# A change to a kernel

A Trainium2 kernel in raw Bass. Each change is traced through the code before it is run; then its result is given, and at the end why.

## The inputs

From the reference program:

~~~python
kernel_name = 'mk_gps_d2_gnn_r32_fb1e00'
~~~

The reference program's inputs, by name, type and shape:

~~~text
x: float32 [625, 512]
src: int32 [10000]
dst: int32 [10000]
L0_gnn_t0: float32 [1]
L0_gnn_mw1_0: float32 [512, 1024]
L0_gnn_mb1_0: float32 [1024]
L0_gnn_mlg_0: float32 [1024]
L0_gnn_mlb_0: float32 [1024]
L0_gnn_mw2_0: float32 [1024, 512]
L0_gnn_mb2_0: float32 [512]
L0_gnn_t1: float32 [1]
L0_gnn_mw1_1: float32 [512, 1024]
L0_gnn_mb1_1: float32 [1024]
L0_gnn_mlg_1: float32 [1024]
L0_gnn_mlb_1: float32 [1024]
L0_gnn_mw2_1: float32 [1024, 512]
L0_gnn_mb2_1: float32 [512]
L0_gnn_t2: float32 [1]
L0_gnn_mw1_2: float32 [512, 1024]
L0_gnn_mb1_2: float32 [1024]
L0_gnn_mlg_2: float32 [1024]
L0_gnn_mlb_2: float32 [1024]
L0_gnn_mw2_2: float32 [1024, 512]
L0_gnn_mb2_2: float32 [512]
L0_gnn_lng_1: float32 [512]
L0_gnn_lnb_1: float32 [512]
L0_gnn_lng_2: float32 [512]
L0_gnn_lnb_2: float32 [512]
L0_gnn_cw: float32 [1536, 512]
L0_gnn_cb: float32 [512]
L0_mix_qkv_w: float32 [512, 1536]
L0_mix_qkv_b: float32 [1536]
L0_mix_ln_g: float32 [512]
L0_mix_ln_b: float32 [512]
L0_mix_out_w: float32 [512, 512]
L0_mix_out_b: float32 [512]
L0_ffn_Wg: float32 [512, 8]
L0_ffn_W1: float32 [8, 512, 64]
L0_ffn_b1: float32 [8, 64]
L0_ffn_W2: float32 [8, 64, 512]
L0_ffn_b2: float32 [8, 512]
L1_gnn_W_e: float32 [8, 512, 64]
L1_gnn_W_r: float32 [8, 512, 64]
L1_gnn_a: float32 [8, 320]
L1_mix_W_qkv: float32 [1536, 512]
L1_mix_b_qkv: float32 [1536]
L1_mix_W_out: float32 [512, 512]
L1_mix_b_out: float32 [512]
L1_ffn_Wg: float32 [512, 8]
L1_ffn_bg: float32 [8]
L1_ffn_W1: float32 [8, 512, 64]
L1_ffn_b1: float32 [8, 64]
L1_ffn_W2: float32 [8, 64, 512]
L1_ffn_b2: float32 [8, 512]
L1_ffn_Ws1: float32 [512, 64]
L1_ffn_bs1: float32 [64]
L1_ffn_Ws2: float32 [64, 512]
L1_ffn_bs2: float32 [512]
~~~

## The kernel

This version passes the check below. Parts that the changes do not touch are left out, as marked.

~~~python
from contextlib import ExitStack
import concourse.bass as bass
from concourse import mybir
F32 = mybir.dt.float32
F16 = mybir.dt.float16
F32R = mybir.dt.float32r
I32 = mybir.dt.int32
U32 = mybir.dt.uint32
ALU = mybir.AluOpType
ACT = mybir.ActivationFunctionType
AX_X = mybir.AxisListType.X
RMAX = bass.bass_isa.ReduceOp.max
N, E, D = 625, 10000, 512
P = 125
NT = N // P
ET = E // P
KC = D // 128
HID = 2 * D
HC = HID // 128
H, HD = 8, 64
LAYERS = 3
ONE_HOTS = 8
TURNS = ET // 2
GATHERS = 4
SCORES = 8
HX = HD + 2
# ... lines 27 to 29 left out
HALF = 2 * ((N + 3) // 4)
# ... lines 31 to 45 left out
WIDE = 96
WP = D + WIDE
HW = 4 * WIDE
ROWS = [("mb1_0", HID), ("mb1_1", HID), ("mb1_2", HID), ("mb2_0", D), ("mb2_1", D), ("mb2_2", D),
        ("lng_1", D), ("lnb_1", D), ("lng_2", D), ("lnb_2", D), ("qkv_b", 3 * D), ("out_b", D),
        ("cb", D), ("f0_b1", D), ("v_b", D), ("b_out", D), ("f1_b", WX), ("a_abs", D),
        ("a_src", D), ("a_dst", D), ("a_dif", D), ("t", LAYERS)]
COLS = [("mlg_0", HC), ("mlb_0", HC), ("mlg_1", HC), ("mlb_1", HC), ("mlg_2", HC), ("mlb_2", HC),
        ("ln_g", KC), ("ln_b", KC), ("q_b", KC), ("k_b", KC), ("a_prd", KC), ("a_difT", KC)]
def offsets(parts):
    at, out = 0, {}
    for name, n in parts:
        out[name] = (at, n)
        at += n
# ... lines 60 to 74 stand in the diff
    jobs = [(("xnT", 0, i), "act") for i in range(NT)]
    jobs += [((name, i), "dve") for name in ("qk", "v") for i in range(NT)]
    for l in range(LAYERS):
        for j in range(KC):
            jobs += [(("den", l, j), "dve"), (("num", l, j), "dve")]
        if l == 0:
            jobs += [(("kv",), "dve")] + [(("u", l, i), "dve") for i in range(EARLY)]
            jobs += lagged(lambda i: [(("qfT", i), "act")], lambda i: [(("mo", i), "dve")],
                           lambda i: [(("moT", i), "act")], lambda i: [(("mw", i), "dve")])
        jobs += lagged(lambda i: [(("u", l, i), "dve")] if l or i >= EARLY else [],
                       lambda i: [(("gT", l, i), "act")],
                       lambda i: [(("y", l, i), "dve")])
        jobs += [(("yT", l, i), "act") for i in range(NT)]
        jobs += lagged(lambda i: [(("cw", l, i), "dve")], lambda i: [],
                       lambda i: [(("xnT", 1, i), "act")] if l + 1 == LAYERS else [])
# ... lines 90 to 98 stand in the diff
            if e in turns:
                jobs += [((name, turns.index(e)) if name != "ctx" else (name,), who)]
    for g in range(NT * H + LAG):
        if g < NT * H:
            jobs += [(("pair", g // H, g % H), "dve")]
        if g >= LAG:
            i, h = divmod(g - LAG, H)
            jobs += [(("exT", i, h), "act")]
    jobs += [(("xnT", 3, i), "act") for i in range(NT)]
    jobs += [(("f1", i), "dve") for i in range(NT)]
    jobs += lagged(lambda i: [(("f1T", i), "act")], lambda i: [(("f1o", i), "dve")])
    return jobs
# ... lines 111 to 117 left out
class PsumRing:
    SLOTS = 4
    def __init__(self, ps, filled, emptied):
        self.ps, self.filled_sem, self.emptied_sem = ps, filled, emptied
        self.psum = [ps[:, 1024 * s:1024 * (s + 1)] for s in range(self.SLOTS)]
        self.place, self.nth, count = {}, [], {"act": 0, "dve": 0}
        self.banks, self.before, last = [], [], {}
        for k, (name, who) in enumerate(psum_jobs()):
# ... lines 126 to 141 left out
    def claim(self, pe, name):
        for k in sorted(self.before[self.place[name]]):
            who, n = self.nth[k]
            pe.wait_ge(self.emptied_sem[who], n)
        return self.slot(name)
    def filled(self, last_matmul):
        last_matmul.then_inc(self.filled_sem, 1)
    def wait_filled(self, eng, name):
        eng.wait_ge(self.filled_sem, self.place[name] + 1)
        return self.slot(name)
    def emptied(self, last_read, name):
        last_read.then_inc(self.emptied_sem[self.nth[self.place[name]][0]], 1)
    def wait_emptied(self, eng, name):
        who, n = self.nth[self.place[name]]
        eng.wait_ge(self.emptied_sem[who], n)
# ... lines 157 to 159 left out
    def did(self, ins):
        ins.then_inc(self.sem, 1)
        self.n += 1
        return self.n
    def wait(self, n=None):
        self.eng.wait_ge(self.sem, self.n if n is None else n)
def build_gps(nc, a, out):
    with ExitStack() as ctx:
        with nc.sbuf_tensor("arena", [128, ARENA], F32) as arena:
            pass
        rounded = {}
        for at, end, name in ((0, 13824, None), (13824, 18944, "ex_low"), (18944, 29184, None),
                              (29184, 34304, "high_0"), (34304, 39424, "high_1"),
                              (39424, ARENA, None)):
            rounded[name] = ctx.enter_context(
                nc.sbuf_tensor(name or f"beneath_{at}", [128, end - at], F32R))
        def sb(name, shape, dt=F32):
            return ctx.enter_context(nc.sbuf_tensor(name, shape, dt))
        signals = {}
        def sig(name):
            if name not in signals:
                signals[name] = ctx.enter_context(nc.semaphore(name))
            return signals[name]
        ps = ctx.enter_context(nc.psum_tensor("ps", [128, 4096], F32))
        ring = PsumRing(ps, sig("psum_filled"), {"act": sig("scalar_emptied"),
                                                 "dve": sig("vector_emptied")})
# ... lines 186 to 199 left out
        small = sb("small", [128, 64 * 16])
        xn = sb("xn", [P, NT, D])
        xnT = sb("xnT", [128, KC, N])
        fill = sb("fill", [128, 200])
        prdx = sb("prdx", [128, 3, H])
        def view(at, *shape, parts=128):
            n = 1
            for s in shape:
                n *= s
            v = arena[0:parts, at:at + n]
            if len(shape) == 2:
                v = v.rearrange("p (a b) -> p a b", a=shape[0])
            if len(shape) == 3:
                v = v.rearrange("p (a b c) -> p a b c", a=shape[0], b=shape[1])
            return v
# ... lines 215 to 223 left out
        def row(name, parts=P, lo=0, n=None):
            at, full = ROW_AT[name]
            n = n or full
            return a["rows"][at + lo:at + lo + n].partition_broadcast(parts)
# ... lines 228 to 281 left out
        f0b2 = view(4480, D)
        f0b1r = view(12800, D, parts=P)
        fh = view(13824, NT, D, parts=P)
        fg1 = view(16384, NT, D, parts=P)
# ... lines 286 to 300 stand in the diff
        edge_iota = view(35600, 320, parts=P).bitcast(F16)[:, 0:N]
        minus_ident = view(35920, 64, parts=P).bitcast(F16)[:, 0:P]
        edge_srcf = view(36050, ET, parts=P)
        edge_dstf = view(36130, ET, parts=P)
        edge_iota32 = view(23040, N, parts=P)
        sc = view(9700, SCORES, H)
        wqkv1 = view(25700, KC, 3 * D)
        ek = view(31844, KC, N)
        kn = view(25700, NT, D, parts=P)
        qT = view(0, KC, N)
        v1 = xn[:, :, :]
        wo1 = view(5500, KC, D)
        ctxb = view(2500, KC, 128)
        oT = xnT
# ... lines 315 to 321 left out
        S = view(34300, SCORED, N, parts=P)
# ... lines 323 to 365 left out
        def _(sp):
            def load(dst, src, name):
                sp.dma_start(dst, src).then_inc(sig(name), 16)
# ... lines 369 to 383 left out
            sp.wait_ge(sig("fill_ready"), 1)
# ... lines 385 to 400 left out
            ring.wait_emptied(sp, ("v", NT - 1))
# ... lines 402 to 404 left out
            ring.wait_emptied(sp, ("mw", NT - 1))
# ... lines 406 to 408 left out
            for l in range(1, LAYERS):
                ring.wait_emptied(sp, ("u", l - 1, NT - 1))
                load(w1, w(f"mw1_{l}"), "w1_loaded")
                load(b1r, row(f"mb1_{l}"), "b1_loaded")
                if l > 1:
                    sp.wait_ge(sig("xl_ready"), NT * (l - 1))
                load(lngr, row(f"lng_{l}"), "lng_loaded")
                load(lnbr, row(f"lnb_{l}"), "lng_loaded")
                ring.wait_emptied(sp, ("y", l - 1, NT - 1))
                load(w2, w(f"mw2_{l}"), "w2_loaded")
                load(b2r, row(f"mb2_{l}"), "b2_loaded")
                ring.wait_emptied(sp, ("cw", l - 1, NT - 1))
                load(cw, w("cw")[:, KC * l:KC * (l + 1), :], "cw_loaded")
            ring.wait_emptied(sp, ("u", LAYERS - 1, NT - 1))
            load(f0w1, w("f0_w1"), "f0_loaded")
            ring.wait_emptied(sp, ("num", LAYERS - 1, KC - 1))
            load(f0b1r, row("f0_b1"), "f0_loaded")
            ring.wait_emptied(sp, ("y", LAYERS - 1, NT - 1))
            load(f0w2, w("f0_w2"), "f0_loaded")
# ... lines 428 to 435 stand in the diff
            for i in range(NT):
                sp.wait_ge(sig("hr_copied"), i + 1)
# ... lines 438 to 443 stand in the diff
                return slice(DT // QUARTERS * q, DT // QUARTERS * (q + 1))
            def first_pairs(q):
                load(pt[0][:, quarter(q)], pairs_by_src[0][0:128, quarter(q)], f"first_{q}")
            def first_stage(q):
                load(stage[:, quarter(q)], pairs_by_src[1][0:128, quarter(q)], f"first_{q}")
            ring.wait_emptied(sp, ("oT", KC - 1))
            sp.wait_ge(sig("scattered_0"), 16 * TURNS)
            first_pairs(0)
            first_pairs(1)
            sp.wait_ge(sig("scattered_1"), 16 * TURNS)
# ... lines 454 to 458 left out
            for i in range(1, NT):
                if i == 2:
                    ring.wait_emptied(sp, ("y1", NT - 1))
                if i >= 3:
                    ring.wait_emptied(sp, ("pair", i - 3, H - 1))
                rows = slice(P * i, P * i + 128)
                load(pt[i % 3], pairs_by_src[0][rows, :], f"pairs_loaded_{i % 3}")
                for b in range(2):
                    sp.wait_ge(sig("merged"), H * (i - 1) + 4 * (b + 1))
                    half = slice(DT // 2 * b, DT // 2 * (b + 1))
                    load(stage[:, half], pairs_by_src[1][rows, half], f"stage_loaded_{b}")
            sp.wait_ge(sig("merged"), NT * H)
# ... lines 471 to 474 left out
            for i in range(NT):
                ring.wait_emptied(sp, ("f1o", i))
                load(out[P * i:P * i + 112, :], x[0:112, i, :], "out_stored")
                load(out[P * i + 112:P * (i + 1), :], x[112:P, i, :], "out_stored")
            sp.wait_ge(sig("out_stored"), 32 * NT)
        @block.gpsimd
        def _(pool):
# ... lines 482 to 528 left out
            for i in range(NT):
# ... lines 530 to 534 left out
                pool.tensor_tensor(o, o, b, ALU.mult).then_inc(sig("kf_ready"), 1)
# ... lines 536 to 538 left out
                if l + 1 < LAYERS:
                    largest_exponent(l + 1)
                    leave_exm_low(l + 1)
            rsqrt_ln(2 * NT)
# ... lines 543 to 549 stand in the diff
                                   .rearrange("p (h e) -> p h e", h=H),
                                   ALU.subtract).then_inc(sig("hr_low_ready"), 1)
            pool.wait_ge(sig("table_stored"), 32 * NT)
            pool.wait_ge(sig("pairs_filled"), 16 * 2 * (NP // 128))
# ... lines 554 to 559 left out
            def scatter(g, n):
                t = 2 * g + n
                pool.wait_ge(sig("product_scored" if n else "gather_scored"), g + 1)
                if g:
                    pool.wait_ge(sig(f"scattered_{n}"), 16 * g)
                pool.indirect_dma_start(
                    out=pairs[n], out_offset=bass.IndirectOffsetOnAxis(
# ... lines 567 to 573 stand in the diff
            for g in range(TURNS):
                scatter(g, 0)
                if g + GATHERS < TURNS:
                    gather(g + GATHERS)
                scatter(g, 1)
            for g in range(NT * H + LAG + SUM_LAG + STATS_LAG):
                i, h = divmod(g, H)
                if i < NT:
# ... lines 582 to 587 left out
                    pool.tensor_tensor(Sg, Sg, counts[:, i, 0:N].bitcast(F32),
                                       ALU.mult).then_inc(sig("pair_weighted"), 1)
# ... lines 590 to 600 left out
        def _(pe):
            mm = pe.matmul
            def turn(name, src_of, widths, at_of=None):
                slot = ring.claim(pe, name)
                for k, n in enumerate(widths):
                    at = at_of(k)
                    src = src_of(k)
                    rows = src.shape[0]
                    last = pe.transpose(slot[0:n, at:at + rows], src, ident[0:rows, 0:rows])
                ring.filled(last)
            def product(slot, m, lhsT_of, rhs_of, ks, n, extra=None):
                for lo in range(0, n, 512):
                    hi = min(lo + 512, n)
                    for k in range(ks):
                        last = mm(slot[0:m, lo:hi], lhsT_of(k), rhs_of(k)[:, lo:hi],
                                  start=(k == 0), stop=(k == ks - 1))
                return last
            def halves_product(slot, m, lhsT_of, rhs_of, ks, n):
                at, cut = across_banks(n).start, n // 2
                for lo, hi in ((0, cut), (cut, n)):
                    for k in range(ks):
                        last = mm(slot[0:m, at + lo:at + hi], lhsT_of(k), rhs_of(k)[:, lo:hi],
                                  start=(k == 0), stop=(k == ks - 1))
                return last
            def nodes(t, i):
                return lambda k: t[:, k, P * i:P * (i + 1)]
# ... lines 627 to 632 left out
            for n, (lo, hi) in enumerate(CHUNKS):
# ... lines 634 to 641 left out
                with pe.Fori(lo, hi) as it:
                    for k in range(ONE_HOTS):
# ... lines 644 to 648 left out
                        for i in range(NT):
                            last = mm(ps[0:P, 512 * i:512 * i + HALF],
# ... lines 651 to 653 left out
                        last.then_inc(sig("one_hots_used"), 1)
# ... lines 655 to 657 left out
            for i in range(NT):
                ring.wait_emptied(pe, ("xnT", 0, i))
# ... lines 660 to 666 left out
            def keys_with_values():
# ... lines 668 to 670 left out
                for h in range(H):
                    at = head_at(h)
                    for i in range(NT):
                        v0 = (HD + 1) * (H * i + h)
                        last = mm(slot[:, at:at + WIDE], kf[:, i, 128 * h:128 * (h + 1)],
# ... lines 676 to 678 left out
            def mix0():
# ... lines 680 to 683 left out
                def attend(i):
# ... lines 685 to 687 left out
                    for h in range(H):
                        at = head_at(h)
                        last = mm(slot[0:P, at:at + WIDE], qfT[:, i % 2, P * h:P * (h + 1)],
# ... lines 691 to 703 left out
            for l in range(LAYERS):
# ... lines 705 to 708 left out
                for j in range(KC):
                    for n, (name, low) in enumerate((("den", ex_low), ("num", exm_low))):
                        slot = ring.claim(pe, (name, l, j))
                        for b in range(2):
                            for part in (high[l][:, n], low):
                                for i in range(NT):
                                    last = mm(slot[:, 512 * b:512 * b + HALF],
# ... lines 716 to 724 left out
                def widen(i):
                    slot = ring.claim(pe, ("u", l, i))
                    for k in range(KC):
                        if i == 0:
                            pe.wait_ge(sig("hT_ready"), KC * l + k + 1)
                        for lo in range(0, HID, 512):
                            last = mm(slot[0:P, lo:lo + 512], nodes(hT, i)(k),
# ... lines 732 to 763 left out
            for i in range(NT):
                slot = ring.claim(pe, ("f0", i))
                ring.wait_emptied(pe, ("xnT", 1, i))
                ring.filled(halves_product(slot, P, nodes(xnT, i), lambda k: f0w1[:, k, :], KC, WP))
# ... lines 768 to 771 left out
            def out_f0(i):
                slot = ring.claim(pe, ("f0o", i))
                ring.wait_emptied(pe, ("f0T", i))
                for k in range(KC):
                    mm(slot[0:P, 0:D], fT[:, i % 2, P * k:P * (k + 1)], f0w2[:, k, :],
# ... lines 777 to 787 stand in the diff
                if e:
                    pe.wait_ge(sig("hotsT_ready"), e)
                for i in range(NT):
                    last = mm(turned[0:P, 128 * i:128 * i + P],
                              edge_hots[e % 2][:, 1, P * i:P * (i + 1)],
                              minus_ident, start=True, stop=True)
                last.then_inc(sig("edge_turned"), 1)
            def edge_product(e):
# ... lines 796 to 799 left out
                for part in (hr_high, hr_low):
                    for i in range(NT):
                        last = mm(product_at[0:P, at:at + D], hotsT[e % 2][:, i, :],
# ... lines 803 to 808 stand in the diff
                    slot, 128, lambda k: wqkv1[:, k, lo + 128 * j:lo + 128 * (j + 1)],
                    lambda k: xnT[:, k, :], KC, N))
            def value(i):
                slot = ring.claim(pe, ("v1", i))
                ring.filled(product(slot, P, nodes(xnT, i), lambda k: wqkv1[:, k, 2 * D:], KC, D))
            def key_turned(j):
                pe.wait_ge(sig("ek_ready"), j + 1)
                turn(("kn", j), lambda k: ek[:, j, P * k:P * (k + 1)], [P] * NT, lambda k: 128 * k)
            def context():
                slot = ring.claim(pe, ("ctx",))
                ring.wait_emptied(pe, ("kn", KC - 1))
                ring.wait_emptied(pe, ("v1", NT - 1))
                for j in range(KC):
                    for i in range(NT):
                        last = mm(slot[:, 128 * j:128 * (j + 1)], kn[:, i, 128 * j:128 * (j + 1)],
                                  v1[:, i, 128 * j:128 * (j + 1)], start=(i == 0),
                                  stop=(i == NT - 1), skip_group_check=True)
                ring.filled(last)
            def attended(j):
                ring.wait_emptied(pe, ("ctx",))
                slot = ring.claim(pe, ("oT", j))
                ring.filled(halves_product(slot, 128, lambda k: ctxb[:, j, :],
                                           lambda k: qT[:, j, :], 1, N))
            def mix1_project(i):
                ring.wait_emptied(pe, ("oT", KC - 1))
# ... lines 834 to 842 stand in the diff
                if e + 1 < TURNS:
# ... lines 844 to 849 stand in the diff
                    key_or_query("qT", 0, QUERIES.index(e))
                if e in VALUES:
                    value(VALUES.index(e))
                if e in KEYS_TURNED:
                    key_turned(KEYS_TURNED.index(e))
                if e == CONTEXT:
                    context()
                if e in ATTENDED:
# ... lines 858 to 863 stand in the diff
            pe.wait_ge(sig("gather_scored"), TURNS)
            pe.wait_ge(sig("product_scored"), TURNS)
            ring.wait_emptied(pe, ("rT", H - 1))
            sums = ring.psum[3]
            for g in range(NT * H + LAG + TURNED_LAG):
                i, h = divmod(g, H)
                if i < NT:
                    slot = ring.claim(pe, ("pair", i, h))
                    ring.filled(halves_product(slot, P, lambda k: lhsx[:, h, P * i:P * (i + 1)],
                                               lambda k: rhsx[:, h, :], 1, N))
# ... lines 874 to 879 left out
                if 0 <= i < NT:
# ... lines 881 to 886 left out
                    for k in range(NT):
                        v0 = (HD + 1) * (H * k + h)
                        last = mm(sums[0:P, at:at + WIDE],
# ... lines 890 to 892 left out
                    last.then_inc(sig("head_summed"), 1)
# ... lines 894 to 896 left out
            for i in range(NT):
                slot = ring.claim(pe, ("f1", i))
                ring.wait_emptied(pe, ("xnT", 3, i))
# ... lines 900 to 915 left out
        def _(act):
# ... lines 917 to 954 left out
            def copy_counts(n):
# ... lines 956 to 958 left out
                act.activation(raw, ps[0:P, 0:512 * NT].rearrange("p (i n) -> p i n", i=NT)
                               [:, :, 0:HALF], ACT.Copy).then_inc(sig("raw_copied"), 1)
# ... lines 961 to 1022 left out
            def mo_turned(i):
# ... lines 1024 to 1026 left out
                for k in range(KC):
                    last = act.activation(moT[:, i % 2, P * k:P * (k + 1)],
# ... lines 1029 to 1033 left out
            for l in range(LAYERS):
                for i in range(NT):
                    slot = ring.wait_filled(act, ("gT", l, i))
                    for k in range(HC):
                        at = four_to_bank(k)
                        last = act.activation(gT[:, k, P * i:P * (i + 1)], slot[:, at:at + P],
# ... lines 1040 to 1058 left out
            for i in range(NT):
                if i >= 2:
                    ring.wait_filled(act, ("f0o", i - 2))
                slot = ring.wait_filled(act, ("f0T", i))
# ... lines 1063 to 1074 stand in the diff
                    act.wait_ge(sig("edge_product"), e - 1)
# ... lines 1076 to 1081 stand in the diff
                                            bias=col(bias, j)), (name, j))
            def k_exponential(j):
                act.wait_ge(sig("kmax_ready"), j + 1)
                act.activation(ek[:, j, :], ek[:, j, :], ACT.Exp, bias=kmax[:, j:j + 1],
                               accum_out=ksum[:, j:j + 1]).then_inc(sig("ek_ready"), 1)
            def k_natural(j):
                ring.wait_emptied(act, ("v1", NT - 1))
                slot = ring.wait_filled(act, ("kn", j))
                ring.emptied(copy(kn[:, :, 128 * j:128 * (j + 1)],
                                  slot[0:P, 0:NT * 128].rearrange("p (i c) -> p i c", i=NT)),
                             ("kn", j))
            def out_turned(j):
                slot = ring.wait_filled(act, ("oT", j))
                ring.emptied(copy(oT[:, j, :], slot[:, across_banks(N)]), ("oT", j))
            def rows_turned(h):
                if h == 0:
                    act.wait_ge(sig("rhsx_terms"), 1)
                slot = ring.wait_filled(act, ("rT", h))
                rows = slot[0:HX, 0:128 * NT].rearrange("p (i n) -> p i n", i=NT)[:, :, 0:P]
                act.activation(rhsx[:, h, :].rearrange("p (i n) -> p i n", i=NT), rows,
                               ACT.Identity, scale=not_last, bias=ident[0:HX, HX - 1:HX])
# ... lines 1103 to 1111 stand in the diff
                    kq_turned("qT", qT, "q_b", QUERIES.index(e - 1))
                if e - 3 in KEYS:
                    k_exponential(KEYS.index(e - 3))
                if e - 1 in KEYS_TURNED:
                    k_natural(KEYS_TURNED.index(e - 1))
                if e - 1 in ATTENDED:
                    out_turned(ATTENDED.index(e - 1))
                if e - 1 in ROWS_TURNED:
                    rows_turned(ROWS_TURNED.index(e - 1))
            for g in range(NT * H + LAG + SUM_LAG):
# ... lines 1122 to 1136 left out
                if 0 <= j < NT and h % 4 == 3:
# ... lines 1138 to 1141 left out
                    for n in range(4):
                        at = 512 * b + WIDE * n
                        last = act.activation(otmp[:, HD * (4 * b + n):HD * (4 * b + n + 1)],
                                              ring.psum[3][0:P, at:at + HD], ACT.Copy,
                                              scale=rden[:, 4 * b + n:4 * b + n + 1])
                    last.then_inc(sig("sums_used"), 1)
# ... lines 1148 to 1161 left out
        def _(v):
            st = Steps(v, sig("vector_step"))
            TT, TS, STT = v.tensor_tensor, v.tensor_scalar, v.scalar_tensor_tensor
# ... lines 1165 to 1203 left out
            TS(neg_dstm, dstm, -1.0, None, ALU.mult).then_inc(sig("hot_terms_ready"), 1)
            TS(neg_dstw, dstw, -1.0, None, ALU.mult).then_inc(sig("hot_terms_ready"), 1)
            def one_hots(k, t):
                TS(one_hot[:, k, 0, :], iota16, srcf[:, t], None, ALU.is_equal)\
                    .then_inc(sig("one_hots_ready"), 1)
                if k % 2 == 0:
                    TS(one_hot[:, k, 1, 0:HALF], iota16[:, 0:HALF], dstm[:, t], dstw[:, t],
                       ALU.is_equal, ALU.mult).then_inc(sig("one_hots_ready"), 1)
# ... lines 1212 to 1224 left out
            def largest_exponent(l):
                st.wait()
                v.reduce_max(zmax[0:P, :], zt, AX_X).then_inc(sig("zmax_ready"), 1)
                v.wait_ge(sig("zall_ready"), l + 1)
                TS(zneg, zall, -1.0, HEADROOM, ALU.mult, ALU.add).then_inc(sig("zneg_ready"), 1)
            def weigh(l, i):
                v.wait_ge(sig("ex_ready"), NT * l + i + 1)
                TT(exm[:, i, :], exm[:, i, :], ex[:, i, :], ALU.mult).then_inc(sig("exm_ready"), 1)
                v.wait_ge(sig("exm_ready"), NT * l + i + 1)
                TT(ex_low[:, i, :], ex[:, i, :], high[l][:, 0, i, :].bitcast(F32),
                   ALU.subtract).then_inc(sig("ex_low_ready"), 1)
            lower, higher = counts[:, :, 0:HALF], counts[:, :, HALF:]
            def unpack(n):
# ... lines 1238 to 1243 left out
                if n == 0:
                    STT(out=lower, in0=higher.bitcast(F32), scalar=-PACK, in1=raw, op0=ALU.mult,
                        op1=ALU.add).then_inc(sig("unpacked"), 1)
# ... lines 1247 to 1251 left out
                last = TT(lower, lower.bitcast(F32), raw, ALU.add)
                last.then_inc(sig("unpacked" if n + 1 < len(CHUNKS) else "counts_ready"), 1)
# ... lines 1254 to 1283 left out
            def squares(i):
                v.wait_ge(sig("squares"), i + 1)
                v.tensor_reduce(nrm2[:, 16 * i:16 * (i + 1)],
                                th[:, i, :].rearrange("p (g e) -> p g e", e=HD),
                                AX_X, ALU.add).then_inc(sig("square_sums"), 1)
# ... lines 1289 to 1301 left out
            def scaled(s, name):
                for i in range(NT):
                    TT(th[:, i, D * s:D * (s + 1)].rearrange("p (g e) -> p g e", e=HD),
                       qk[:, i, D * s:D * (s + 1)].rearrange("p (g e) -> p g e", e=HD),
                       rn[:, 16 * i + H * s:16 * i + H * (s + 1)].unsqueeze(2)
                       .to_broadcast([P, H, HD]), ALU.mult).then_inc(sig(name), 1)
# ... lines 1308 to 1310 left out
            TT(tn, nrm2, rn, ALU.mult).then_inc(sig("norms_ready"), 1)
# ... lines 1312 to 1315 left out
            def aggregate(l, j):
# ... lines 1317 to 1330 left out
                TT(xT[:, j, :], xT[:, j, :], r[:, 0:N], ALU.add).then_inc(sig("hT_ready"), 1)
# ... lines 1332 to 1336 left out
            for i in range(NT):
                v.wait_ge(sig("q_logs"), i + 1)
                TT(q2[:, i, :].rearrange("p (h e) -> p h e", h=H),
                   q2[:, i, :].rearrange("p (h e) -> p h e", h=H),
                   pw[:, i, :].unsqueeze(2).to_broadcast([P, H, HD]),
                   ALU.mult).then_inc(sig("q_powers"), 1)
# ... lines 1343 to 1345 left out
            for i in range(NT):
# ... lines 1347 to 1351 left out
                TT(o, o, b, ALU.mult).then_inc(sig("qf_ready"), 1)
# ... lines 1353 to 1386 left out
            for l in range(LAYERS):
# ... lines 1388 to 1394 left out
                for i in range(NT + 2):
# ... lines 1396 to 1410 left out
                    if j >= 0:
                        if l:
# ... lines 1413 to 1418 left out
                            STT(out=xl[:, j, :], in0=y, scalar=0.0, in1=xl[:, j, :],
                                op0=ALU.max, op1=ALU.add).then_inc(sig("xl_ready"), 1)
# ... lines 1421 to 1466 left out
            def fg_in(i):
                ring.wait_emptied(v, ("f0", i))
                for n, t in ((2, fg1), (0, fg2)):
                    STT(out=t[:, i, :], in0=fh[:, i, :], scalar=p12[:, n, i:i + 1],
                        in1=f0b1r, op0=ALU.mult, op1=ALU.add).then_inc(sig("f0_in"), 1)
            def fg_sum(i):
                v.wait_ge(sig("f0_gelu"), 2 * (i + 1))
                TT(fg1[:, i, :], fg1[:, i, :], fg2[:, i, :], ALU.add).then_inc(sig("fg_ready"), 1)
# ... lines 1475 to 1482 left out
            two_weights("f0_gap", "f0_exp", 1)
            for i in range(2, NT):
                fg_in(i)
# ... lines 1486 to 1528 stand in the diff
                st.did(v.tensor_copy(prdx[HD:HX, n, :],
                                     ident[HD:HX, HX - 1 - n:HX - n].to_broadcast([2, H])))
            TS(not_last, ident[0:HX, HX - 1:HX], -1.0, 1.0, ALU.mult, ALU.add)\
                .then_inc(sig("rhsx_terms"), 1)
            v.wait_ge(sig("edge_iota_ready"), 1)
            st.did(v.tensor_copy(edge_iota, edge_iota32))
# ... lines 1535 to 1543 stand in the diff
                    .then_inc(sig("kmax_ready"), 1)
            def values(i):
                slot = ring.wait_filled(v, ("v1", i))
                ring.emptied(TT(v1[:, i, :], slot[0:P, 0:D], v1r, ALU.add), ("v1", i))
            def context():
# ... lines 1549 to 1552 left out
                slot = ring.wait_filled(v, ("ctx",))
                for j in range(KC):
                    for g in range(2):
                        r = slice(HD * g, HD * (g + 1))
                        last = TS(ctxb[r, j, HD * g:HD * (g + 1)],
# ... lines 1558 to 1560 left out
            def mix1_out(i):
                v.wait_ge(sig("wo1_loaded"), 32)
                slot = ring.wait_filled(v, ("y1", i))
                st.did(TT(x[:, i, :], x[:, i, :], b1or, ALU.add))
                st.wait()
                ring.emptied(TT(x[:, i, :], x[:, i, :], slot[0:P, 0:D], ALU.add), ("y1", i))
            def one_hots_of_edges(e):
# ... lines 1568 to 1570 left out
                st.did(TS(edge_hots[e % 2][:, 0, :], edge_iota, edge_dstf[:, t], None,
                          ALU.is_equal))
                st.wait()
                STT(out=edge_hots[e % 2][:, 1, :], in0=edge_iota, scalar=edge_srcf[:, t],
# ... lines 1575 to 1581 stand in the diff
                if t >= SCORES:
                    v.wait_ge(sig(f"scattered_{n}"), 16 * ((t - SCORES) // 2 + 1))
                v.tensor_reduce(sc[0:P, t % SCORES, :], src.rearrange("p (h e) -> p h e", h=H),
                                AX_X, ALU.add)\
# ... lines 1586 to 1591 stand in the diff
                    one_hots_of_edges(g + 2)
                if g >= 2:
                    v.wait_ge(sig("product_scored"), g - 1)
# ... lines 1595 to 1598 left out
                TT(gd[0:P, k, :], gd[0:P, k, :], gs[0:P, k, :], ALU.subtract)\
# ... lines 1600 to 1686 left out
            def g1_of(i):
# ... lines 1688 to 1697 left out
                STT(out=h3, in0=h3, scalar=0.0, in1=comb.unsqueeze(2).to_broadcast([P, H, HD]),
                    op0=ALU.max, op1=ALU.mult).then_inc(sig("g1_ready"), 1)
# ... lines 1700 to 1758 left out
~~~

## The check

Each version is built for the chip and then run in the instruction-level simulator with its race detector on. The run must end, and the outputs must be finite and agree with the reference within bounds. A version can fail by a data race, a semaphore race, a deadlock, NaN or inf, wrong values, a read of memory that it has not written, or a refusal by the build. The simulator fills memory that was never written with NaN and refuses most reads of bytes that still belong to an earlier tile. The race detector takes semaphore waits and drains, with what follows from them, as order. Queue order serves between TensorE's matmuls and transposes, except in the row-tile case below; on another engine it does not order a compute instruction's write after an earlier compute instruction's read, whatever the distance. It also counts as data races, when nothing orders them, two engines on one PSUM bank and 32-partition quadrant, reads included; two matmuls from different row tiles of one tiling mode into one bank and quadrant; and two Pool instructions in which different Q7 cores both read or both write the same 16 partitions, the cores being counted from each operand's start partition. A wait on an engine's compute instruction covers its earlier compute instructions. Most reads of SBUF or PSUM bytes last written under another tensor's name are refused, padding included.

## Change 1, to the kernel above

~~~diff
--- before.py
+++ after.py
@@ -60,15 +60,16 @@
     return out, at
 ROW_AT, ROW_LEN = offsets(ROWS)
 COL_AT, COL_LEN = offsets(COLS)
-BESIDE_EDGES = ("kT", "qT", "v1", "kn", "ctx", "oT", "y1", "rT")
-KEYS = (1, 3, 5, 7)
-QUERIES = (9, 11, 13, 15)
-VALUES = (16, 18, 19, 21, 23)
-KEYS_TURNED = (24, 25, 26, 27)
-CONTEXT = 29
-ATTENDED = (30, 31, 32, 33)
-ROWS_TURNED = (32, 33, 34, 35, 36, 37, 38, 39)
-PROJECTED = (34, 36, 38, TURNS, TURNS + 1)
+BESIDE_EDGES = ("he", "kT", "qT", "v1", "kn", "ctx", "oT", "y1", "rT")
+HE = (-1, 0, 2, 4, 6)
+KEYS = (7, 9, 11, 13)
+QUERIES = (14, 16, 18, 19)
+VALUES = (21, 23, 24, 26, 28)
+KEYS_TURNED = (29, 30, 31, 32)
+CONTEXT = 34
+ATTENDED = (35, 36, 37, 38)
+ROWS_TURNED = (35, 36, 37, 38, 39, TURNS, TURNS + 1, TURNS + 2)
+PROJECTED = (TURNS, TURNS + 1, TURNS + 2, TURNS + 3, TURNS + 4)
 SCORED = 6
 TURNED = 3
 def psum_jobs():
@@ -90,9 +91,9 @@
     jobs += [(("f0", i), "dve") for i in range(NT)]
     jobs += lagged(lambda i: [(("f0T", i), "act")], lambda i: [(("f0o", i), "dve")],
                    lambda i: [], lambda i: [(("xnT", 2, i), "act")])
-    jobs += [(("hre", i), "dve") for i in range(NT)]
+    jobs += [(("hr", i), "act") for i in range(NT)] + [(("he", 0), "act")]
     for e in range(PROJECTED[-1] + 1):
-        for turns, name, who in ((KEYS, "kT", "act"), (QUERIES, "qT", "act"),
+        for turns, name, who in ((HE, "he", "act"), (KEYS, "kT", "act"), (QUERIES, "qT", "act"),
                                  (VALUES, "v1", "dve"), (KEYS_TURNED, "kn", "act"),
                                  ((CONTEXT,), "ctx", "dve"), (ATTENDED, "oT", "act"),
                                  (ROWS_TURNED, "rT", "act"), (PROJECTED, "y1", "dve")):
@@ -286,15 +287,18 @@
         fg2 = view(18944, NT, D, parts=P)
         fT = view(21504, 2, KC * P)
         wer = view(5000, KC, 2 * D)
-        ar = view(9096, 4, D, parts=P)
+        a_abs = view(9096, D, parts=P)
+        a_ends = view(24100, 3, D)
+        folds = view(0, 4, D)
+        a_abs_wide = folds[:, 3, :]
+        terms = small[:, 128:192].rearrange("p (k n h) -> p k n h", k=KC, n=2)
         hea = view(11144, NT * H * (HD + 1) + WIDE - HD - 1, parts=P)
         hrx = view(36800, NT * H * HX, parts=P).rearrange("p (i h e) -> p i h e", i=NT, h=H)
         hr_high, hr_low = low[:, 0], low[:, 1]
-        tmp = view(18944, 3, D, parts=P)
         gs = view(18944, GATHERS, D)
         gd = view(20992, GATHERS, D)
         difs = [view(23040 + D * n, D, parts=P) for n in range(2)]
-        edge_hots = [view(4220 + N * n, N, parts=P).bitcast(F16)
+        edge_hots = [view(9800 + N * n, N, parts=P).bitcast(F16)
                      .rearrange("p (s n) -> p s n", s=2) for n in range(2)]
         hotsT = [rounded["high_1"][0:P, 40 + N * n:40 + N * (n + 1)]
                  .rearrange("p (i e) -> p i e", i=NT) for n in range(2)]
@@ -428,8 +432,10 @@
             load(f0b2, a["f0_b2"], "f0_loaded")
             ring.wait_emptied(sp, ("cw", LAYERS - 1, NT - 1))
             load(wer, w("w_er"), "gat_loaded")
-            for n, name in enumerate(("a_abs", "a_src", "a_dst", "a_dif")):
-                load(ar[:, n, :], row(name), "gat_loaded")
+            load(a_abs, row("a_abs"), "gat_loaded")
+            for n, name in enumerate(("a_src", "a_dst", "a_dif")):
+                load(a_ends[:, n, :], row(name, 128), "gat_loaded")
+            load(a_abs_wide, row("a_abs", 128), "gat_loaded")
             ring.wait_emptied(sp, ("f0o", NT - 1))
             load(wqkv1, w("w_qkvT"), "mix1_loaded")
             load(v1r, row("v_b"), "mix1_loaded")
@@ -438,6 +444,7 @@
                 t = table[P * i:P * (i + 1), :].rearrange("p (h e) -> p h e", h=H)
                 load(t[0:112], hrx[0:112, i, :, 0:HD], "table_stored")
                 load(t[112:P], hrx[112:P, i, :, 0:HD], "table_stored")
+            ring.wait_emptied(sp, ("he", NT - 1))
             load(wo1, w("w_outT"), "wo1_loaded")
             load(b1or, row("b_out"), "wo1_loaded")
             def quarter(q):
@@ -543,7 +550,7 @@
             pool.iota(edge_iota32, pattern=[[1, N]], base=0, channel_multiplier=0,
                       allow_small_or_imprecise_dtypes=True).then_inc(sig("edge_iota_ready"), 1)
             for i in range(NT):
-                pool.wait_ge(sig("hr_high_ready"), i + 1)
+                ring.wait_emptied(pool, ("hr", i))
                 pool.tensor_tensor(hr_low[:, i, :].rearrange("p (h e) -> p h e", h=H),
                                    hrx[:, i, :, 0:HD],
                                    hr_high[:, i, :].bitcast(F32)
@@ -567,7 +574,6 @@
                         ap=pairi[:, t:t + 1], axis=0),
                     in_=sc[:, t % SCORES, :], in_offset=None
                 ).then_inc(sig(f"scattered_{n}"), 16)
-            pool.wait_ge(sig("tmp_free"), 1)
             pool.wait_ge(sig("spare_loaded"), 32)
             for g in range(GATHERS):
                 gather(g)
@@ -777,11 +783,11 @@
                        start=(k == 0), stop=False)
                 ring.filled(mm(slot[0:P, 0:D], twos[:, :], f0b2, start=False, stop=True))
             lagged(turn_f0, out_f0, lambda i: None, lambda i: turn_xn(2, [i]))
-            pe.wait_ge(sig("gat_loaded"), 80)
-            for i in range(NT):
-                slot = ring.claim(pe, ("hre", i))
+            pe.wait_ge(sig("gat_loaded"), 96)
+            for i in range(NT):
+                slot = ring.claim(pe, ("hr", i))
                 ring.wait_emptied(pe, ("xnT", 2, i))
-                ring.filled(product(slot, P, nodes(xnT, i), lambda k: wer[:, k, :], KC, 2 * D))
+                ring.filled(product(slot, P, nodes(xnT, i), lambda k: wer[:, k, D:2 * D], KC, D))
             turned, product_at = ring.psum[2], ring.psum[3]
             def edge_turn(e):
                 pe.wait_ge(sig("edge_hots_ready"), e + 1)
@@ -803,6 +809,15 @@
                                   part[:, i, :], start=(part is hr_high and i == 0),
                                   stop=(part is hr_low and i == NT - 1))
                 last.then_inc(sig("edge_product"), 1)
+            def sources(i):
+                slot = ring.claim(pe, ("he", i))
+                for k in range(KC):
+                    mm(slot[0:P, 0:D], xnT[:, k, P * i:P * (i + 1)], wer[:, k, 0:D],
+                       start=(k == 0), stop=(k == KC - 1))
+                    last = mm(slot[0:P, D:D + 2 * H], xnT[:, k, P * i:P * (i + 1)],
+                              terms[:, k].rearrange("p n h -> p (n h)"),
+                              start=(k == 0), stop=(k == KC - 1))
+                ring.filled(last)
             def key_or_query(name, lo, j):
                 slot = ring.claim(pe, (name, j))
                 ring.filled(halves_product(
@@ -834,9 +849,10 @@
                 pe.wait_ge(sig("wo1_loaded"), 32)
                 slot = ring.claim(pe, ("y1", i))
                 ring.filled(product(slot, P, nodes(oT, i), lambda k: wo1[:, k, :], KC, D))
-            ring.wait_emptied(pe, ("hre", NT - 1))
-            pe.wait_ge(sig("hrx_ready"), NT)
+            ring.wait_emptied(pe, ("hr", NT - 1))
             edge_turn(0)
+            pe.wait_ge(sig("terms_ready"), KC)
+            sources(0)
             pe.wait_ge(sig("hr_low_ready"), NT)
             pe.wait_ge(sig("mix1_loaded"), 32)
             for e in range(PROJECTED[-1] + 1):
@@ -844,6 +860,8 @@
                     edge_turn(e + 1)
                 if e < TURNS:
                     edge_product(e)
+                if e in HE:
+                    sources(HE.index(e))
                 if e in KEYS:
                     key_or_query("kT", D, KEYS.index(e))
                 if e in QUERIES:
@@ -858,6 +876,7 @@
                     attended(ATTENDED.index(e))
                 if e in ROWS_TURNED:
                     h = ROWS_TURNED.index(e)
+                    ring.wait_emptied(pe, ("he", NT - 1))
                     turn(("rT", h), lambda k: hrx[:, k, h, :], [HX] * NT, lambda k: 128 * k)
                 if e in PROJECTED:
                     mix1_project(PROJECTED.index(e))
@@ -1063,12 +1082,11 @@
                 ring.emptied(copy(fT[:, i % 2, :], slot[:, 0:KC * P]), ("f0T", i))
             xn_turned(2)
             for i in range(NT):
-                slot = ring.wait_filled(act, ("hre", i))
+                slot = ring.wait_filled(act, ("hr", i))
                 act.activation(hrx[:, i, :, 0:HD],
-                               slot[0:P, D:2 * D].rearrange("p (h e) -> p h e", h=H), ACT.Copy)\
+                               slot[0:P, 0:D].rearrange("p (h e) -> p h e", h=H), ACT.Copy)\
                    .then_inc(sig("hr_copied"), 1)
-                act.activation(hr_high[:, i, :], slot[0:P, D:2 * D], ACT.Copy)\
-                   .then_inc(sig("hr_high_ready"), 1)
+                ring.emptied(act.activation(hr_high[:, i, :], slot[0:P, 0:D], ACT.Copy), ("hr", i))
             def edge_turned(e):
                 act.wait_ge(sig("edge_turned"), e + 1)
                 if e >= 2:
@@ -1076,6 +1094,16 @@
                 act.activation(hotsT[e % 2], ring.psum[2][0:P, 0:128 * NT]
                                .rearrange("p (i n) -> p i n", i=NT)[:, :, 0:P], ACT.Copy)\
                    .then_inc(sig("hotsT_ready"), 1)
+            hea4 = hea[:, 0:NT * H * (HD + 1)].rearrange("p (i h e) -> p i h e", i=NT, h=H)
+            def sources(i):
+                if i == 0:
+                    act.wait_ge(sig("hea_ready"), 2)
+                slot = ring.wait_filled(act, ("he", i))
+                act.activation(hea4[:, i, :, 0:HD],
+                               slot[0:P, 0:D].rearrange("p (h e) -> p h e", h=H), ACT.Copy)
+                ring.emptied(act.activation(
+                    hrx[:, i, :, HD:HX],
+                    slot[0:P, D:D + 2 * H].rearrange("p (n h) -> p h n", n=2), ACT.Copy), ("he", i))
             def kq_turned(name, dst, bias, j):
                 slot = ring.wait_filled(act, (name, j))
                 ring.emptied(act.activation(dst[:, j, :], slot[:, across_banks(N)], ACT.Identity,
@@ -1103,9 +1131,11 @@
                 ring.emptied(act.activation(lhsx[:, h, :].rearrange("p (i n) -> p i n", i=NT),
                                             rows, ACT.Identity, scale=prdx_of(0, h),
                                             bias=prdx_of(1, h)), ("rT", h))
-            for e in range(TURNS + 1):
+            for e in range(ROWS_TURNED[-1] + 2):
                 if e < TURNS:
                     edge_turned(e)
+                if e - 1 in HE:
+                    sources(HE.index(e - 1))
                 if e - 1 in KEYS:
                     kq_turned("kT", ek, "k_b", KEYS.index(e - 1))
                 if e - 1 in QUERIES:
@@ -1486,43 +1516,32 @@
                 if i > 2:
                     fg_sum(i - 1)
             fg_sum(NT - 1)
+            v.wait_ge(sig("gat_loaded"), 96)
+            def by_head(t):
+                return t.rearrange("p (h e) -> p h e", h=H)
+            def fold_destinations(k):
+                st.did(TT(folds[:, 0, :], wer[:, k, 0:D], a_ends[:, 1, :], ALU.mult))
+                st.wait()
+                v.tensor_reduce(terms[:, k, 0, :], by_head(folds[:, 0, :]), AX_X, ALU.add)\
+                    .then_inc(sig("folded"), 1)
+                v.wait_ge(sig("folded"), k + 1)
+            def fold_sources(k):
+                st.did(TT(folds[:, 1, :], wer[:, k, 0:D], a_ends[:, 0, :], ALU.mult))
+                st.did(TT(folds[:, 2, :], wer[:, k, D:2 * D], a_ends[:, 2, :], ALU.mult))
+                st.wait()
+                st.did(TT(folds[:, 1, :], folds[:, 1, :], folds[:, 2, :], ALU.subtract))
+                st.wait()
+                v.tensor_reduce(terms[:, k, 1, :], by_head(folds[:, 1, :]), AX_X, ALU.add)\
+                    .then_inc(sig("terms_ready"), 1)
+                v.wait_ge(sig("terms_ready"), k + 1)
             for i in range(NT):
                 add_to_x(("f0o", i), i)
                 ring.wait_emptied(v, ("f0o", i))
                 stats_of_x(i)
                 if i:
                     normed_x(i - 1)
+                    fold_destinations(i - 1)
             normed_x(NT - 1)
-            v.wait_ge(sig("gat_loaded"), 80)
-            flat = hea[:, 0:NT * H * (HD + 1)]
-            hea4 = flat.rearrange("p (i h e) -> p i h e", i=NT, h=H)
-            st.did(v.memset(flat.rearrange("p (g e) -> p g e", e=HD + 1)[:, :, HD:HD + 1], 1.0))
-            st.did(v.memset(hea[:, NT * H * (HD + 1):], 0.0))
-            st.did(TT(ar[:, 3, :], ar[:, 3, :], ar[:, 0, :], ALU.subtract))
-            st.wait()
-            st.did(TS(ar[:, 0, :], ar[:, 0, :], 2.0, None, ALU.mult))
-            st.wait()
-            for i in range(NT):
-                slot = ring.wait_filled(v, ("hre", i))
-                v.wait_ge(sig("hr_high_ready"), i + 1)
-                ring.emptied(v.tensor_copy(hea4[:, i, :, 0:HD],
-                                           slot[0:P, 0:D].rearrange("p (h e) -> p h e", h=H)),
-                             ("hre", i))
-                ring.wait_emptied(v, ("hre", i))
-                he_i, hr_i = hea4[:, i, :, 0:HD], hrx[:, i, :, 0:HD]
-                for n, t in ((2, he_i), (1, he_i), (3, hr_i)):
-                    st.did(TT(tmp[:, n - 1, :].rearrange("p (h e) -> p h e", h=H), t,
-                              ar[:, n, :].rearrange("p (h e) -> p h e", h=H), ALU.mult))
-                st.wait()
-                st.did(v.tensor_reduce(hrx[:, i, :, HD],
-                                       tmp[:, 1, :].rearrange("p (h e) -> p h e", h=H),
-                                       AX_X, ALU.add))
-                st.did(TT(tmp[:, 0, :], tmp[:, 0, :], tmp[:, 2, :], ALU.subtract))
-                st.wait()
-                v.tensor_reduce(hrx[:, i, :, HD + 1],
-                                tmp[:, 0, :].rearrange("p (h e) -> p h e", h=H),
-                                AX_X, ALU.add).then_inc(sig("hrx_ready"), 1)
-                v.wait_ge(sig("hrx_ready"), i + 1)
             v.wait_ge(sig("prdx_loaded"), 16 * 2 * 3)
             st.did(TT(prdx[0:HD, 1, :], prdx[0:HD, 1, :], prdx[0:HD, 2, :], ALU.subtract))
             for n in range(2):
@@ -1535,9 +1554,14 @@
             st.did(v.tensor_copy(edge_srcf, srci[0:P, :]))
             st.did(v.tensor_copy(edge_dstf, dsti[0:P, :]))
             st.did(v.memset(sc, 0.0))
+            flat = hea[:, 0:NT * H * (HD + 1)]
+            v.memset(flat.rearrange("p (g e) -> p g e", e=HD + 1)[:, :, HD:HD + 1], 1.0)\
+                .then_inc(sig("hea_ready"), 1)
+            v.memset(hea[:, NT * H * (HD + 1):], 0.0).then_inc(sig("hea_ready"), 1)
+            st.did(TT(a_ends[:, 2, :], a_ends[:, 2, :], a_abs_wide, ALU.subtract))
+            st.did(TS(a_abs, a_abs, 2.0, None, ALU.mult))
             st.did(TS(minus_ident, ident[0:P, 0:P], -1.0, None, ALU.mult))
             st.wait()
-            v.sem_inc(sig("tmp_free"), 1)
             def k_largest(j):
                 ring.wait_emptied(v, ("kT", j))
                 v.tensor_reduce(kmax[:, j:j + 1], ek[:, j, :], AX_X, ALU.max, negate=True)\
@@ -1575,7 +1599,7 @@
                     in1=edge_hots[e % 2][:, 0, :], op0=ALU.is_equal, op1=ALU.subtract)\
                     .then_inc(sig("edge_hots_ready"), 1)
             def weighted_rise(dst, src, name):
-                STT(out=dst, in0=src, scalar=0.0, in1=ar[:, 0, :], op0=ALU.max,
+                STT(out=dst, in0=src, scalar=0.0, in1=a_abs, op0=ALU.max,
                     op1=ALU.mult).then_inc(sig(name), 1)
             def score(src, g, n):
                 t = 2 * g + n
@@ -1586,6 +1610,8 @@
                     .then_inc(sig("product_scored" if n else "gather_scored"), 1)
             one_hots_of_edges(0)
             one_hots_of_edges(1)
+            for k in range(KC):
+                fold_sources(k)
             for g in range(TURNS):
                 k, dif = g % GATHERS, difs[g % 2]
                 if g + 2 < TURNS:
~~~

### Trace

1. Hunks in order.
- Schedule: new `HE`, later `KEYS`…`PROJECTED`. TURNS = 80 // 2 = 40.
- `psum_jobs`: `hre` (dve) becomes `hr` and `he` (both act).
- Views: `a_abs` 9096–9608, `a_ends` 24100–25636, `folds` 0–2048 with `a_abs_wide` = words 1536–2048, `terms` = `small` 128–192, `edge_hots` 9800–11050. `tmp` and `ar` go.
- SP: six `gat_loaded` loads; `wo1` waits for `("he", NT-1)`.
- Pool: waits for `hr` emptied; `tmp_free` goes.
- PE: `hr` product of width D, `sources`, a new wait before `rT`.
- Act: empties `hr`, gains `sources`, longer loop.
- Vector: `fold_destinations`, `fold_sources`, memsets of `hea`; the old `hre` block goes.

2. Do the ring jobs match the engines' order? PE fills `hr` 0–4, then `he` 0 before the loop, then `he` 1–4 at e = 0, 2, 4, 6. The job list adds `("he", 0)` by hand, and `HE.index(0)` = 1. Act takes `he` 0 at e = 0 (e-1 = -1), `he` 1 at e = 1 and `he` 4 at e = 7, then `kT` 0 at e = 8. These agree.

3. Does the start deadlock? PE does `edge_turn(0)`, which needs one `edge_hots_ready`. Vector makes two edge one-hots and then four `fold_sources`, giving `terms_ready` = 4 = KC. PE then runs `sources(0)`. Act does `edge_turned(0)`, then `sources(0)`, whose `hea_ready` ≥ 2 comes from two memsets ahead of the folds. No cycle in the printed lines.

4. Late turns. `rT` runs at e = 35–42 and `y1` at 40–44. The Act loop is `range(44)`, so its last trip covers e-1 = 42, which is `rT` 7. PE runs 45 trips. The Vector loop that calls `mix1_out` is left out; the old `PROJECTED` already held TURNS and TURNS + 1.

5. Are the folds algebraically right? The old column HD was he·a_dst; HD+1 was he·a_src minus hr·(a_dif − a_abs). `a_ends` holds a_src, a_dst, a_dif. `terms[:, k, 0]` uses index 1 (a_dst). `terms[:, k, 1]` uses index 0 minus the `wer` upper half times index 2, after `a_abs_wide` is subtracted. The doubled `a_abs` is a different buffer, so its scaling does not disturb `a_abs_wide`. The shapes, [128, 512] reduced to [128, 8], match. The values follow if the operands are intact.

6. PSUM of `sources`. Columns 0–511 are one bank and 512–527 the next. The two accumulation groups are interleaved over k, but in separate banks. The Trainium skill's PSUM page says that a `first_mm` clears only its own bank, so neither partial sum is lost. Act reads after `wait_filled` on the last matmul. Closed.

7. `wer` against `wo1` (5500–7548 inside 5000–9096). `wo1` waits for `he` 4 emptied, which follows every PE read. Vector's folds precede through `terms_ready`. Closed by `ring.wait_emptied(sp, ("he", NT - 1))`.

8. Removal of `tmp_free`. Gathers write 18944–23040, where `fg2` and `fT` were. `table_stored` follows `hr_copied`, which follows PE's `hr`, which is behind the f0 turns and `f0o`. `fg_sum` reached PE through `fg_ready`. The removed wait guarded `tmp`, which is gone. Closed.

9. `edge_hots` 9800–11050 against `sc` 9700–9764, `a_abs` up to 9608 and `hea` from 11144: disjoint. Their first writes follow `gat_loaded` ≥ 96, which is six loads of 16.

10. `rT` reads `hrx` columns HD and HD+1, written by Act's second copy of each `he`. The new PE wait on `he` 4 emptied covers all five, and the emptied `hr` wait covers columns 0–63. Both are met before e = 35.

11. Who owns words 0–2048 when `a_abs_wide` is loaded? SP's sequence is: `f0w1` after the last `u`; `f0w2` and `f0b2` after the last `y`; then `ring.wait_emptied(sp, ("cw", LAYERS - 1, NT - 1))`; then all six `gat_loaded` loads, the sixth into 1536–2048. There is no wait on `("f0", …)` between them. The wait on `f0o` comes only afterwards.

12. At that moment the f0 stage is still to come. PE's `f0` jobs follow the last `cw` and read `f0w1[:, k, :]`; `f0o` reads `f0w2`. The views of `f0w1` and `f0w2` are left out, so their addresses cannot be read directly. Printed facts bear on them. `f0w1` is KC × WP = 4 × 608 = 2432 words and `f0w2` is 4 × 512 = 2048; together they are 4480, exactly where `f0b2 = view(4480, D)` begins. `f0b2` ends at 4992, and `wer`, which must coexist with f0, begins at 5000. The other printed tenants of 0–4480 (`qT`, `ctxb`, old `edge_hots`) all come after f0.

13. Under that packing, in either order, words 1536–2048 hold f0 weights. With `f0w1` first (0–2432) the DMA overwrites part of it while PE's `f0` matmuls read it, ordered only by `cw`. With `f0w2` first (0–2048) the DMA writes the bytes of the `f0w2` load with no wait on that load, and `f0o` reads them later. The Trainium skill's DMA page says two DMAs are not ordered by sharing a queue; only the completion semaphore orders them. Vector's `gat_loaded` wait after `fg_sum` orders Vector's use and does not hold back the DMA.

14. The other `folds` rows. `fold_destinations` writes 0–512 only after `f0o` 0 is filled, when all f0 reads on PE are done. That suits a dead `f0w1`. Vector has that protection and the load does not, which strengthens step 13.

15. `a_ends` at 24100–25636 misses `difs` (ends 24064), `fT` (ends 22504) and `wqkv1` (starts 25700). Earlier tenants are left out, so it stays open but unsupported as a fault.

16. Weighing. Ring order, algebra, PSUM banks and removed waits close. The fault that stands is the early load into `folds[:, 3, :]`, guarded only by `cw` while f0 is still to read its weights. It rests on the exact packing of 0–4480 rather than on a printed view, so some doubt remains. The detector would meet an unordered DMA write and matmul read before any wrong value is compared. The forecast is a data race on SBUF.

Verdict before the run: it fails with a data race (chance of passing: 30 in 100).

### Result

The version failed with a data race.

~~~text
RaceCondition: Single-core race (core 0)
WRITE(arena) without proper synchronization with prior op WRITE(arena) that updates f0_loaded to 16, but this WRITE only waited on f0_loaded >= 0. Both are SDMA packets (numbered per (queue, engine) ring, over the whole run, in the order their producers registered them): prior is packets on HWDGE queue of SP (qSPDynamicHW) engines 0,1,2,3,4,5,6,7,8,9,10,11,12,13,14,15 (#48 on engine 0); current is packets on HWDGE queue of SP (qSPDynamicHW) engines 0,1,2,3,4,5,6,7,8,9,10,11,12,13,14,15 (#57 on engine 0): same ring (engine 0), but no packet from #48 up to (not including) #57 carries DMB or WB,  [cut]
Prior Instruction I-111 :  SP DMACopy wait:S[vector_emptied]>=82 out=[dt.float32@arena_set:[[40500, 128], [608, 4], [1, 608]]] in=[dt.float32@in_f0_w1_set:[[608, 128], [77824, 4], [1, 608]]] queue=qSPDynamicHW mode=Copy oob_is_err=True cce_op=AluOpType.bypass single_packet=False ant_dge_precooked=True  update:S[f0_loaded]+=16
Current Instruction I-123 :  SP DMACopy out=[dt.float32@arena_set+1536:[[40500, 128], [1, 512]]] in=[dt.float32@in_rows_set+11336:[[0, 128], [1, 512]]] queue=qSPDynamicHW mode=Copy oob_is_err=True cce_op=AluOpType.bypass single_packet=False ant_dge_precooked=True  update:S[gat_loaded]+=16
~~~

## Trying a fix

Steps 11 and 13 found it. Prior I-111 loads `f0w1` into words 0–2432 and raises `f0_loaded` to 16; current I-123 writes `a_abs_wide`, `arena_set+1536`, unwaited. Needed: the last `f0` emptied. Waiting for `f0o` would deadlock, since Vector awaits `gat_loaded` before emptying it.

~~~diff
--- before.py
+++ after.py
@@ -436,4 +436,5 @@
             for n, name in enumerate(("a_src", "a_dst", "a_dif")):
                 load(a_ends[:, n, :], row(name, 128), "gat_loaded")
+            ring.wait_emptied(sp, ("f0", NT - 1))
             load(a_abs_wide, row("a_abs", 128), "gat_loaded")
             ring.wait_emptied(sp, ("f0o", NT - 1))
~~~

Emptying `f0` 4 follows the last matmul that reads `f0w1`, and those matmuls follow its load, so the write is ordered after both. Vector empties `f0` before it waits for `gat_loaded` ≥ 96, so no cycle arises, and the count stays six loads. What remains is risk from left-out lines: tenants of `small` 128–192, and Vector's calls of `mix1_out` for the later `PROJECTED` turns. Chance of passing: 72 in 100.

The patched version passed the check.

The pass confirms that no race is left at the sixth load; it was not run on a chip. The forecast's "those matmuls follow its load" rests on a left-out wait of PE. The patch cures the fault and keeps the change. "Needed: the last `f0` emptied" asks for more than the hazard does: by the printed lines, `ring.wait_filled(sp, ("f0", NT - 1))` would cover the matmuls' reads as well; it was not tried.

## Why change 1 failed

Sharing the ring gives no order between two writes: by the Trainium skill's DMA page a later DMA on one queue is not ordered after an earlier one's writes; the completion semaphore is what orders them. Before the change no printed `gat_loaded` load wrote below word 5000, and the Vector products went to `tmp` at 18944, clear of f0's weights.

A chip is exposed too. A landed row replaces `f0w1` columns 320–607 of k = 2 and 0–223 of k = 3, and PE's `f0` products may still have to read them. A wait on `f0_loaded` alone would leave that.

The trace in hindsight. Steps 11 to 13 decided it. Step 12 rested on left-out views and inferred the packing from 2432 + 2048 = 4480; the message confirms `f0w1` at word 0, which settles the order that step 13 left open.

Step 13 ties the two-load collision to "With `f0w2` first"; it is the `f0w1` load that collides, with `f0w1` first. Step 16 is false in "an unordered DMA write and matmul read before any wrong value": the pair reported is two DMA writes. The matmul-read race of step 13 was not reported, and the patched version's wait on `f0` orders that pair too. Step 15's doubt about earlier tenants of 24100–25636 is eased by the patched version, which keeps `a_ends` there and passes.

To carry over. When a new buffer is laid over an older one and any part of it is filled by DMA, check the waits that the issuing engine makes before that load against the older buffer's last writer and last reader; a wait before the compute engine's use of the buffer does not hold the load back.
